# A change to a kernel

A Trainium2 kernel in raw Bass. Each change is traced through the code before it is run; then its result is given, and at the end why.

## The inputs

From the reference program:

~~~python
kernel_name = 'mk_xattn_ffn_d1_seqx_r2_d8ec2c'
~~~

The reference program's inputs, by name, type and shape:

~~~text
x: float32 [8, 100, 512]
ctx_1024: float32 [8, 722, 512]
L0_xattn_in_proj_w: float32 [1536, 512]
L0_xattn_in_proj_b: float32 [1536]
L0_xattn_out_proj_w: float32 [512, 512]
L0_xattn_out_proj_b: float32 [512]
L0_xattn_wq: float32 [512, 512]
L0_xattn_bq: float32 [512]
L0_xattn_wk: float32 [512, 512]
L0_xattn_bk: float32 [512]
L0_xattn_wv: float32 [512, 512]
L0_xattn_bv: float32 [512]
L0_xattn_w1: float32 [2048, 512]
L0_xattn_b1: float32 [2048]
L0_xattn_w2: float32 [512, 2048]
L0_xattn_b2: float32 [512]
L0_xattn_g1: float32 [512]
L0_xattn_be1: float32 [512]
L0_xattn_g2: float32 [512]
L0_xattn_be2: float32 [512]
L0_xattn_g3: float32 [512]
L0_xattn_be3: float32 [512]
L0_ffn_Wg: float32 [512, 8]
L0_ffn_w1: float32 [512, 2048]
L0_ffn_w2: float32 [2048, 512]
~~~

## The kernel

This version passes the check below. Parts that the changes do not touch are left out, as marked.

~~~python
from contextlib import ExitStack
import concourse.bass as bass
from concourse import mybir
F32 = mybir.dt.float32
F32R = mybir.dt.float32r
ALU = mybir.AluOpType
ACT = mybir.ActivationFunctionType
AX = mybir.AxisListType
P = 128
B, T, D = 8, 100, 512
M = 722
FF = 2048
# ... lines 13 to 15 left out
HB = B // 2
KC = D // P
# ... lines 18 to 24 left out
EPS = 1e-5
# ... lines 26 to 99 left out
def build(nc, x, ctxt, ctxn, wvo, wts, consts, g3, be3, out):
    with ExitStack() as ctx:
        def sem(name):
            return ctx.enter_context(nc.semaphore(name))
# ... lines 104 to 160 left out
        WS = [sb("WS%d" % i, r, o + 8192, [P, KC, D]) for i, (r, o) in enumerate(wat[:3])]
        mid = sb("mid", "R5", 20480, [P, 2, HALF])
        VH, VL = [sb(name, "R4", o, [P, KC, D], F32R) for name, o in (("VH", 0), ("VL", 8192))]
        OH, OL = [sb(name, "R1", o, [P, KC, D], F32R) for name, o in (("OH", 0), ("OL", 8192))]
        VR, OR = [sb(name, "R2", o, [P, KC, D]) for name, o in (("VR", 0), ("OR", 8192))]
        off = [0]
        def small(name, shape, dt=F32):
            size = 4
            for s in shape[1:]:
                size *= s
            t = sb(name, "C", off[0], shape, dt)
            off[0] += (size + 31) // 32 * 32
            return t
        ident = small("ident", [P, P])
        cst = small("cst", [P, C_ALL])
        u_o = sb("u_o", "R2", 16384, [P, D])
        u_q = sb("u_q", "R2", 25600, [P, D])
        u_k = sb("u_k", "R2", 27648, [P, D])
        gv = small("gv", [P, 2 * KC])
        qk = small("qk", [P, KC])
        qks = small("qks", [P, 1])
        ones1 = small("ones1", [P, 1])
        wgS = small("wgS", [P, KC, 2 * NE], F32R)
        vob = small("vob", [P, KC])
        bnst = small("bnst", [T, B, 6])
        mv = small("mv", [T, B, 2])
        veps = small("veps", [T, HB])
        rstd = small("rstd", [T, B])
        nmr = small("nmr", [T, B])
        nhalf = small("nhalf", [T, HB])
        smx = small("smx", [T, B])
        snb = small("snb", [T, B])
        ssum = small("ssum", [T, B])
        srec = small("srec", [T, B])
        cshift = small("cshift", [T, B])
        gl, gtop, gexp = [sb(name, "R5", o, [T, B, NE]) for name, o in (("gl", 7296), ("gtop", 7552), ("gexp", 7808))]
        gsm = small("gsm", [T, 8, B])
        assert off[0] <= 2976, off[0]
# ... lines 199 to 205 stand in the diff
        weights_loaded = sem("weights_loaded")
        ct_loaded = [sem("ct_loaded0"), sem("ct_loaded1")]
        cn_loaded = [sem("cn_loaded0"), sem("cn_loaded1"), sem("cn_loaded2")]
        xres_loaded = sem("xres_loaded")
        gb_loaded = sem("gb_loaded")
        stored = sem("stored")
        tails_stored = sem("tails_stored")
        pool_init = sem("pool_init")
        pads_set = sem("pads_set")
        pool_step = sem("pool_step")
        rstd_ready = sem("rstd_ready")
        xres_ready = sem("xres_ready")
        w_high = sem("w_high")
        w_low = sem("w_low")
        w_low_pool = sem("w_low_pool")
        w0_low = sem("w0_low")
        wk_low_pool = sem("wk_low_pool")
        v_high, v_low = sem("v_high"), sem("v_low")
        o_high, o_low = sem("o_high"), sem("o_low")
        o_low_pool = sem("o_low_pool")
        vo_made = sem("vo_made")
        vo_high, vo_low = sem("vo_high"), sem("vo_low")
        vo_bias, vob_ready = sem("vo_bias"), sem("vob_ready")
        ct_high, ct_low = sem("ct_high"), sem("ct_low")
        cn_high, cn_low = sem("cn_high"), sem("cn_low")
        cn_low_pool = sem("cn_low_pool")
        small_high, small_low = sem("small_high"), sem("small_low")
        gemm_done = sem("gemm_done")
        act_evac, dve_evac = sem("act_evac"), sem("dve_evac")
        dve_step = sem("dve_step")
        stats_ready = sem("stats_ready")
        nmr_ready = sem("nmr_ready")
        tok_ready = sem("tok_ready")
        to_tok = sem("to_tok")
        to_feat = sem("to_feat")
        x_affine = sem("x_affine")
        x_high, x_ready = sem("x_high"), sem("x_ready")
        s_scores, s_max, s_exp, s_norm = sem("s_scores"), sem("s_max"), sem("s_exp"), sem("s_norm")
# ... lines 244 to 301 left out
            ks, es = [(0, 0), (2, 0), (2, D // 2), (0, D // 2)][i]
            return [w[SLOT[n]][:, ks:ks + 2, es:es + D // 2] for w in (WH, WL, WS)]
        def raw_block(ks, es):
            return WR[:, 2 * ks:2 * ks + 2, es * D // 2:(es + 1) * D // 2]
        def sums(t):
            lo, whole = [w[0][:, 2 * t:2 * t + 2, :] if t < 3 else w[1][:, :, :] for w in (TL, TS)]
            return TH[:, 2 * t:2 * t + 2, :], lo, whole
        def product(n, i, e):
            return gemm_count(n, 0, 2 * i + e)
        operand = {}
        for n in range(NU):
            operand[n] = (XH, XL)
        operand[U_VO] = (QH, QL)
        operand[U_CV] = (AH, AL)
        for j in range(NF):
            operand[U_F + 2 * j + 1] = operand[U_M + 2 * j + 1] = (AH, AL)
        def wait_operand(eng, n, h, k):
            if n in (U_Q, U_K):
                eng.wait_ge(x_ready, KC * h + k + 1)
            elif n == U_VO:
                eng.wait_ge(s_att_low, KC * h + k + 1)
            elif n == U_A:
                eng.wait_ge(x_ready, 8 + KC * h + k + 1)
            elif n == U_CV:
                eng.wait_ge(c_attT_low, HB * (h + 1))
            elif n >= U_F and (n - U_F) % 2:
                eng.wait_ge(dve_evac, dve_count(n - 1, h, k))
            elif n < U_M:
                eng.wait_ge(x_ready, 16 + KC * h + k + 1)
            else:
                eng.wait_ge(x_ready, 24 + KC * h + k + 1)
        block = ctx.enter_context(nc.Block())
        @block.sync
        def _(sp):
            def load_x(i):
                sp.dma_start(tok[0:TA, 2 * i:2 * i + 2, :], x[2 * i:2 * i + 2, 0:TA].rearrange("b t d -> t b d")
                             ).then_inc(x_loaded[i], 16)
            def load_x_tail(h):
# ... lines 340 to 347 stand in the diff
            load_x(0)
            load_x(1)
            load_vo(2)
            load_vo(3)
            sp.dma_start(WR[:, 0:2, :], wts[0, :, 0:2, :]).then_inc(w0_loaded, 16)
            sp.dma_start(WR[:, 2:KC, :], wts[0, :, 2:KC, :]).then_inc(weights_loaded, 16)
            load_x_tail(1)
            load_x(2)
            load_x(3)
            sp.dma_start(cst[:, :], consts).then_inc(consts_loaded, 16)
            sp.dma_start(WRK[:, :, :], wts[1]).then_inc(wk_loaded, 16)
            def load_weights(n):
                i = LOADED.index(n)
                if n == S_CQ:
                    wait_w_low(sp, U_Q, KC - 1)
                    wait_w_low(sp, U_Q, KC // 2 - 1)
                elif LOADED[i - 1] in STRASSEN:
                    at = STRASSEN.index(LOADED[i - 1])
                    sp.wait_ge(block_sum, 4 * (at + 1))
                    sp.wait_ge(block_low, 7 * at + 3)
                else:
                    wait_w_low(sp, LOADED[i - 1], KC - 1)
                if n == S_CK:
                    sp.wait_ge(u_q_ready, 1)
                elif n == U_CV:
                    sp.wait_ge(u_k_ready, 1)
                sp.dma_start(WR[:, :, :], wts[i]).then_inc(weights_loaded, 16)
            def load_ct(b):
                for i in range(2):
                    if b >= 1:
                        sp.wait_ge(ct_low, 2 * (b - 1) + i + 1)
                    sp.dma_start(ctR[:, 2 * i:2 * i + 2, :],
                                 ctxt[b, 2 * P * i:2 * P * (i + 1), :].rearrange("(k p) m -> p k m", p=P)
                                 ).then_inc(ct_loaded[i], 16)
            def load_cn(b):
                if b == 0:
                    wait_w_low(sp, U_K, KC // 2 - 1)
                    wait_w_low(sp, U_K, KC - 1)
                for i in range(3):
                    if b >= 1:
                        wait_cn_low(sp, b - 1, i)
                    if b == 0 and i == 2:
                        sp.wait_ge(pads_set, 1)
                    full = 2 if i < 2 else 1
                    sp.dma_start(cnR[:, 2 * i:2 * i + full, :],
                                 ctxn[b, 2 * P * i:2 * P * i + full * P, :].rearrange("(c p) d -> p c d", p=P)
                                 ).then_inc(cn_loaded[i], 16)
                    if i == 2:
                        rows = (MC - 1) * P
                        sp.dma_start(cnR[0:MLA, MC - 1, :], ctxn[b, rows:rows + MLA, :]).then_inc(cn_loaded[i], 16)
                        sp.dma_start(cnR[MLA:ML, MC - 1, :], ctxn[b, rows + MLA:M, :]).then_inc(cn_loaded[i], 16)
# ... lines 399 to 403 left out
            load_weights(U_CV)
            load_cn(1)
            load_ct(2)
            load_weights(U_F)
            load_ct(3)
            for b in range(B):
                if b + 2 < B:
                    load_cn(b + 2)
                if b + 4 < B:
                    load_ct(b + 4)
            load_weights(U_F + 1)
            load_weights(U_F + 2)
            sp.wait_ge(block_sum, 4)
            sp.wait_ge(c_attT, B)
            sp.dma_start(tok[0:TA, :, :], x[:, 0:TA].rearrange("b t d -> t b d")).then_inc(xres_loaded, 16)
            sp.dma_start(tok[TA:T, :, :], x[:, TA:T].rearrange("b t d -> t b d")).then_inc(xres_loaded, 16)
            sp.dma_start(g3b[:, :], g3.partition_broadcast(P)).then_inc(gb_loaded, 16)
            sp.dma_start(be3b[:, :], be3.partition_broadcast(P)).then_inc(gb_loaded, 16)
            for n in range(U_F + 3, NU):
                load_weights(n)
            def store(b, a, c):
                sp.dma_start(out[b:b + 2, 0:TA, a:c].rearrange("b t d -> t b d"),
                             outb[0:TA, b:b + 2, a:c]).then_inc(stored, 16)
            last = (KC - 1) * P
            for b in range(0, HB, 2):
                sp.wait_ge(out_ready, b + 2)
                store(b, 0, D)
            for b in range(HB, B, 2):
                sp.wait_ge(out_ready, b + 2)
                store(b, 0, last)
            for b in range(HB, B, 2):
                sp.wait_ge(out_ready, HB + b + 2)
                store(b, last, D)
            sp.wait_ge(stored, 16 * 6)
            sp.wait_ge(tails_stored, 16 * 3)
        @block.gpsimd
        def _(pool):
            pool.memset(ident[:, :], 0.0).then_inc(pool_step, 1)
# ... lines 442 to 458 stand in the diff
                for k in chunks:
                    pool.wait_ge(w_high, KC * WHOLE.index(n) + k + 1)
                    pool.tensor_tensor(WL[SLOT[n]][:, k, :], WR[:, k, :], raw(WH[SLOT[n]][:, k, :]),
                                       ALU.subtract).then_inc(w_low_pool, 1)
            def split_cn(b, i):
                pool.wait_ge(cn_high, 3 * b + i + 1)
                pool.tensor_tensor(cnL[:, 2 * i:2 * i + 2, :], cnR[:, 2 * i:2 * i + 2, :],
                                   raw(cnH[:, 2 * i:2 * i + 2, :]), ALU.subtract).then_inc(cn_low_pool, 1)
            def split_o(k):
                pool.wait_ge(o_high, k + 1)
                pool.tensor_tensor(OL[:, k, :], OR[:, k, :], raw(OH[:, k, :]), ALU.subtract).then_inc(o_low_pool, 1)
            def sum_blocks(n):
                pool.wait_ge(weights_loaded, 16 * LOADED.index(n))
                if BEFORE[n] is None:
                    pool.wait_ge(c_attT, B)
                    pool.wait_ge(ct_low, 2 * B)
                else:
                    pool.wait_ge(gemm_done, gemm_through(BEFORE[n]))
                if n == U_F + 4:
                    pool.wait_ge(gemm_done, gemm_through(U_F + 2))
                done = 4 * STRASSEN.index(n)
                a11, a12, a21, a22 = raw_block(0, 0), raw_block(1, 0), raw_block(0, 1), raw_block(1, 1)
                s2, s3, s1, s4 = [blocks(n, i)[2] for i in range(3, 7)]
                pool.tensor_tensor(s1, a21, a22, ALU.add).then_inc(block_sum, 1)
                pool.wait_ge(block_sum, done + 1)
                pool.tensor_tensor(s2, s1, a11, ALU.subtract).then_inc(block_sum, 1)
                pool.wait_ge(block_sum, done + 2)
                pool.tensor_tensor(s4, a12, s2, ALU.subtract).then_inc(block_sum, 1)
                pool.tensor_tensor(s3, a11, a21, ALU.subtract).then_inc(block_sum, 1)
            def sum_features(f):
                if f == 0:
                    pool.wait_ge(x_ready, 24)
                else:
                    pool.wait_ge(x_copied, 2 * KC)
                b11, b21 = XF[0][:, 0:2, :], XF[0][:, 2:4, :]
                b12, b22 = XF[1][:, 0:2, :], XF[1][:, 2:4, :]
                t2, t3, t4, t1 = [sums(t)[2] for t in range(4)]
                pool.tensor_tensor(t1, b12, b11, ALU.subtract).then_inc(feature_sum, 1)
# ... lines 497 to 535 left out
            for b in range(B):
                pool.tensor_tensor(tok[:, b, :], tok[:, b, :], be3b[0:T, :], ALU.add).then_inc(xres_ready, 1)
# ... lines 538 to 548 left out
        def _(pe):
# ... lines 550 to 641 left out
            def to_features(i, h, tiles):
                pe.wait_ge(tok_ready, 8 * i + HB * (h + 1))
                if i == 0 and h == 1:
                    pe.wait_ge(vo_low, KC)
                first = 0 if i == 0 and h == 0 else 4
                for k in range(KC):
                    for j in range(HB):
                        mm = pe.transpose(ps[:, first + k, j * T:(j + 1) * T], tiles[:, j, k * P:(k + 1) * P],
                                          ident[0:T, 0:T])
                    mm.then_inc(to_feat, 1)
            def to_tokens(i, h, n, src, chunks=range(KC)):
                for k in chunks:
                    pe.wait_ge(dve_evac, dve_count(n, h, k))
                    if (i, h, k) == (4, 1, KC - 1):
                        pe.wait_ge(out_ready, 2 * HB)
                    for j in range(HB):
                        if (i, h, k, j) == (4, 1, KC - 1, HB // 2):
                            pe.wait_ge(dve_evac, dve_count(n, h, k) + 1)
                        if k:
                            pass
                        elif i == 2 and h == 0:
                            pe.wait_ge(*((c_exp, B) if j < 2 else (c_probT_low, B)))
                        elif i == 4 and h == 1:
                            pe.wait_ge(out_ready, j + 1)
                        elif h == 1:
                            pe.wait_ge(x_ready, 8 * i + j + 1)
                            if i == 3:
                                pe.wait_ge(x_copied, j + 1)
                        else:
                            pe.wait_ge(x_ready, 8 * min(i, 4))
                        mm = pe.transpose(ps[0:T, 4 + j, k * P:(k + 1) * P], src[h][:, k, j * T:(j + 1) * T],
                                          ident[:, :])
                        if k == KC - 1 or (i, h, k) == (4, 1, KC - 2):
                            mm.then_inc(to_tok, 1)
            def self_scores(h):
                pe.wait_ge(act_evac, act_count(U_K, h, KC - 1))
                pe.wait_ge(x_ready, 2 * KC)
                for j in range(HB):
                    cols = slice(j * T, (j + 1) * T)
                    for k in range(KC):
# ... lines 682 to 691 stand in the diff
                if k % 2 == 0:
                    pe.wait_ge(o_low, k // 2 + 1)
                else:
                    pe.wait_ge(o_low_pool, k // 2 + 1)
                for e in range(KC):
                    mm = pe.matmul(ps[:, 4 + e, :], VH[:, k, e * P:(e + 1) * P], OL[:, k, :], start=False,
                                   stop=(k == KC - 1))
                    if k == KC - 1:
                        mm.then_inc(vo_made, 1)
            def combine_bias():
                pe.wait_ge(x_ready, 2 * KC)
                pe.wait_ge(u_o_ready, 1)
                for e in range(KC):
                    mm = pe.matmul(ps[:, 7, e:e + 1], u_o[:, e * P:(e + 1) * P], ones1[:, :], start=True, stop=True)
                mm.then_inc(vo_bias, 1)
            def combine_cross(k):
                wait_w_low(pe, S_CQ, k)
                wait_w_low(pe, S_CK, k)
                qh, ql = WH[SLOT[S_CQ]], WL[SLOT[S_CQ]]
                kh, kl = WH[SLOT[S_CK]], WL[SLOT[S_CK]]
                if k == 0:
                    pe.wait_ge(gv_ready, 2)
                for e in range(KC):
                    if k == 0:
                        pe.wait_ge(dve_evac, dve_count(U_VO, 1, e))
                    dst, cols = ps[:, e, :], slice(e * P, (e + 1) * P)
                    pe.matmul(dst, qh[:, k, cols], kh[:, k, :], start=(k == 0), stop=False)
                    pe.matmul(dst, qh[:, k, cols], kl[:, k, :], start=False, stop=False)
                    mm = pe.matmul(dst, ql[:, k, cols], kh[:, k, :], start=False, stop=(k == KC - 1))
                    if k == KC - 1:
                        mm.then_inc(qk_made, 1)
            def combine_cross_bias(g, u, ready):
                pe.wait_ge(ready, 1)
                pe.wait_ge(dve_evac, dve_count(U_VO, 0, g))
                pe.wait_ge(s_att_low, KC + g + 1)
                for e in range(KC):
                    mm = pe.matmul(ps[:, g, HALF + e:HALF + e + 1], u[:, e * P:(e + 1) * P], ones1[:, :],
                                   start=True, stop=True)
# ... lines 730 to 793 left out
                    wait_cn_low(pe, b, c // 2)
                    ph, pl = ptH[b % 2][:, c * T:(c + 1) * T], ptL[b % 2][:, c * T:(c + 1) * T]
                    pe.matmul(ps[0:T, 2, :], ph, cnH[:, c, :], start=(c == 0), stop=False)
                    pe.matmul(ps[0:T, 2, :], ph, cnL[:, c, :], start=False, stop=False)
                    pe.matmul(ps[0:T, 2, :], pl, cnH[:, c, :], start=False,
                              stop=(c == MC - 1)).then_inc(c_chunk, 1)
            def cross_attend_transpose(b):
                pe.wait_ge(c_att_sb, b + 1)
                if b == 0:
                    pe.wait_ge(dve_evac, dve_count(U_A, 1, 3))
                else:
                    pe.wait_ge(c_attT_low, b)
                for k in range(KC):
                    mm = pe.transpose(ps[:, 3, k * T:(k + 1) * T], utok[:, b % 2, k * P:(k + 1) * P],
                                      ident[0:T, 0:T])
                mm.then_inc(c_attT, 1)
            def gate_rows(h):
                pe.wait_ge(x_ready, 32)
                pe.wait_ge(x_copied, 2 * KC)
                for k in range(KC):
                    pe.matmul(ps[0:2 * NE, 4 + h, 0:HALF], wgS[:, k, :], half(XH, h, k), start=(k == 0), stop=False)
                    mm = pe.matmul(ps[0:2 * NE, 4 + h, 0:HALF], wgS[:, k, :], half(XL, h, k), start=False,
                                   stop=(k == KC - 1))
                mm.then_inc(g_rows, 1)
            def gate_columns():
                pe.wait_ge(g_rows_sb, 2)
                for b in range(B):
                    mm = pe.transpose(ps[0:T, 6, 2 * NE * b:2 * NE * (b + 1)], glog[:, b * T:(b + 1) * T],
                                      ident[0:2 * NE, 0:2 * NE])
                mm.then_inc(g_cols, 1)
            def units(stretch):
                for n, h in stretch:
                    if n not in STRASSEN:
                        unit(n, h)
                    elif h == 0:
                        strassen(n)
            tiles = [tok[:, 0:HB, :], tok[:, HB:B, :]]
            tiles2 = [tok2[:, 0:HB, :], tok2[:, HB:B, :]]
# ... lines 832 to 842 stand in the diff
            unit(U_K, 0, [1, 2, 3])
            unit(U_Q, 1)
            self_scores(0)
            unit(U_K, 1)
            self_prob_transpose(0)
            combine_bias()
            self_scores(1)
            self_attend(0)
            unit(U_VO, 0, [0, 1, 2])
            self_prob_transpose(1)
            unit(U_VO, 0, [3])
            self_attend(1)
            to_tokens(1, 0, U_VO, XS)
            unit(U_VO, 1, [0])
            combine_cross_bias(1, u_q, u_q_ready)
            unit(U_VO, 1, [1])
            combine_cross_bias(2, u_k, u_k_ready)
            unit(U_VO, 1, [2])
            to_features(1, 0, tiles[0])
            unit(U_VO, 1, [3])
            combine_cross(0)
            to_tokens(1, 1, U_VO, XS)
            combine_cross(1)
            combine_cross(2)
            combine_cross(3)
            to_features(1, 1, tiles[1])
            unit(U_A, 0)
            unit(U_A, 1, [0])
            cross_scores(0)
            unit(U_A, 1, [1])
            key_bias_columns()
            unit(U_A, 1, [2, 3])
            cross_prob_transpose(0)
            cross_scores(1)
            for b in range(B):
                cross_attend(b)
                if b + 1 < B:
                    cross_prob_transpose(b + 1)
# ... lines 881 to 924 left out
        def _(act):
# ... lines 926 to 1020 left out
            def normalise(i, h, dst):
                act.wait_ge(nmr_ready, 2 * i + h + 1)
                for j in range(HB // 2, HB):
                    b = HB * h + j
                    src = tok[:, b, :] if i in (0, 3) else ps[0:T, 4 + j, :]
                    act.activation(dst[:, j, :], src, ACT.Identity, bias=nmr[:, b:b + 1],
                                   scale=rstd[:, b:b + 1]).then_inc(tok_ready, 1)
# ... lines 1028 to 1049 left out
                act.wait_ge(s_max, h + 1)
                for j in range(HB):
                    b = HB * h + j
                    ex = act.activation(sprob[h][:, j, :], ps[0:T, 4 + h, j * T:(j + 1) * T], ACT.Exp,
                                        bias=snb[:, b:b + 1], scale=SCALE, accum_out=ssum[:, b:b + 1])
                ex.then_inc(s_exp, 1)
            def self_probT(h):
                act.wait_ge(s_probT, h + 1)
                act.activation(sprobT[h][:, :, :].rearrange("p a b -> p (a b)"), ps[0:T, 6 + h, 0:HALF],
                               ACT.Copy).then_inc(s_probT_sb, 1)
            def self_attended(h):
                for k in range(KC):
                    act.wait_ge(s_att, KC * h + k + 1)
                    act.activation(half(QH, h, k), ps[:, k, 0:HALF], ACT.Copy).then_inc(s_att_high, 1)
            def cross_exp(b):
                act.wait_ge(c_max, b + 1)
                if b >= 2:
                    act.wait_ge(c_probT, b - 1)
                act.activation(prob[b % 2][:, 0:M].rearrange("p (i m) -> p i m", i=2), ps[0:T, 4:6, 0:MH],
                               ACT.Exp, bias=snb[:, b:b + 1], scale=SCALE,
                               accum_out=ssum[:, b:b + 1]).then_inc(c_exp, 1)
            def cross_probT(b):
                act.wait_ge(c_probT, b + 1)
                if b >= 2:
                    act.wait_ge(c_chunk, MC * (b - 1))
                act.activation(ptH[b % 2][:, :].rearrange("p (i m) -> p i m", i=2), ps[:, 6:8, 0:3 * T],
                               ACT.Copy).then_inc(c_probT_high, 1)
            def cross_attended(b):
                act.wait_ge(c_chunk, MC * (b + 1))
                act.wait_ge(c_rec, b + 1)
                if b >= 2:
                    act.wait_ge(c_attT, b - 1)
                act.activation(utok[:, b % 2, :], ps[0:T, 2, :], ACT.Copy,
                               scale=srec[:, b:b + 1]).then_inc(c_att_sb, 1)
            def cross_attendedT(b):
                act.wait_ge(c_attT, b + 1)
                act.activation(tokens(AH, b), ps[:, 3, 0:KC * T].rearrange("p (k t) -> p k t", k=KC),
                               ACT.Copy).then_inc(c_attT_high, 1)
# ... lines 1088 to 1100 stand in the diff
            split_weights(U_Q, 2)
            split_weights(U_Q, 3)
            for e in range(KC):
                act.wait_ge(vo_made, e + 1)
                act.activation(WH[SLOT[U_VO]][:, e, :], ps[:, 4 + e, :], ACT.Copy).then_inc(vo_high, 1)
            act.wait_ge(consts_loaded, 16)
            act.activation(wgS[:, :, 0:NE], cst[:, C_WG:C_ALL].rearrange("p (k e) -> p k e", k=KC),
                           ACT.Copy).then_inc(small_high, 1)
            for k in range(KC):
                split_weights(U_K, k)
            unit(U_Q, 0, [0, 1, 2])
            normalise(0, 1, tiles[1])
            unit(U_Q, 0, [3])
            unit(U_K, 0, [0])
            norm_features(0, 1)
            unit(U_K, 0, [1, 2, 3])
            split_ct(0, 0)
            unit(U_Q, 1)
            self_exp(0)
            split_ct(0, 1)
            unit(U_K, 1)
            self_probT(0)
            self_exp(1)
            self_attended(0)
            unit(U_VO, 0, [0, 1, 2])
            self_probT(1)
            unit(U_VO, 0, [3])
            self_attended(1)
            normalise(1, 0, tiles[0])
            norm_features(1, 0)
            split_cn(0, 0)
            split_cn(0, 1)
            normalise(1, 1, tiles[1])
            split_cn(0, 2)
            act.wait_ge(qk_made, KC)
            for e in range(KC):
                act.activation(WH[SLOT[U_A]][:, e, :], ps[:, e, :], ACT.Copy).then_inc(qk_high, 1)
            norm_features(1, 1)
# ... lines 1139 to 1170 left out
            normalise(2, 0, xn[0])
# ... lines 1172 to 1178 left out
            normalise(2, 1, xn[1])
# ... lines 1180 to 1183 left out
            normalise(3, 0, tiles2[0])
# ... lines 1185 to 1190 left out
            normalise(3, 1, tiles2[1])
# ... lines 1192 to 1218 left out
        def _(dve):
            steps = [0]
            def settle(ins):
                steps[0] += 1
                ins.then_inc(dve_step, 1)
                dve.wait_ge(dve_step, steps[0])
# ... lines 1225 to 1237 left out
            def unit(n, h, groups=range(KC)):
                for e in groups:
# ... lines 1240 to 1245 left out
                    if kind == "split":
                        dve.scalar_tensor_tensor(out=half(AL, h, e), in0=src, scalar=gv[:, e:e + 1],
                                                 in1=raw(half(AH, h, e)), op0=ALU.add,
# ... lines 1249 to 1255 left out
                    elif kind == "down_residual":
                        dve.scalar_tensor_tensor(out=half(acc, h, e), in0=src,
                                                 scalar=cst[:, C_B2 + e:C_B2 + e + 1], in1=half(XF, h, e),
                                                 op0=ALU.add, op1=ALU.add).then_inc(dve_evac, 1)
                    elif kind == "residual":
                        col = C_CBV
                        bias = vob[:, e:e + 1] if n == U_VO else cst[:, col + e:col + e + 1]
                        settle(dve.scalar_tensor_tensor(out=half(XS, h, e), in0=src,
                                                        scalar=bias,
                                                        in1=raw(half(XH, h, e)), op0=ALU.add, op1=ALU.add))
                        dve.tensor_tensor(half(XS, h, e), half(XS, h, e), raw(half(XL, h, e)),
                                          ALU.add).then_inc(dve_evac, 1)
                    elif kind == "down_first":
                        dve.tensor_copy(half(acc, h, e), src).then_inc(dve_evac, 1)
                    elif kind == "down_add":
                        dve.wait_ge(dve_evac, dve_count(n - 2, h, e))
                        dve.tensor_tensor(half(acc, h, e), src, half(acc, h, e), ALU.add).then_inc(dve_evac, 1)
# ... lines 1273 to 1290 left out
            def strassen(n):
                at = STRASSEN.index(n)
                def add(i, e, dst, other, done, op=ALU.add, col=None):
# ... lines 1294 to 1297 left out
                    if col is not None and KINDS[n] == "relu_bias":
                        col += C_B1 + KC * ((n - U_F) // 2)
                        dve.scalar_tensor_tensor(out=dst, in0=src, scalar=cst[:, col:col + 1], in1=other,
                                                 op0=ALU.add, op1=op).then_inc(done, 1)
# ... lines 1302 to 1309 left out
                for e in range(2):
                    dve.wait_ge(first_copied, 2 * at + e + 1)
                    add(1, e, half(AT, 0, e), mid[:, e, :], before_relu, col=e)
# ... lines 1313 to 1316 left out
                for e in range(2):
                    add(2, e, mid[:, e, :], mid[:, e, :], two_summed)
                low(0)
                low(1)
                for e in range(2):
                    dve.wait_ge(two_summed, 2 * at + e + 1)
                    add(3, e, half(AT, 1, 2 + e), mid[:, e, :], three_summed)
                for e in range(2):
                    dve.wait_ge(three_summed, 2 * at + e + 1)
                    add(4, e, half(AT, 0, 2 + e), half(AT, 1, 2 + e), before_relu, ALU.subtract, 2 + e)
                low(2)
                low(3)
                for e in range(2):
                    add(5, e, mid[:, e, :], mid[:, e, :], four_summed)
                    add(5, e, half(AT, 1, 2 + e), half(AT, 1, 2 + e), before_relu, col=2 + e)
                low(4)
                low(5)
                for e in range(2):
                    dve.wait_ge(four_summed, 2 * at + e + 1)
                    add(6, e, half(AT, 1, e), mid[:, e, :], before_relu, col=e)
                low(6)
                low(7)
            def units(stretch):
                for n, h in stretch:
                    if n not in STRASSEN:
                        unit(n, h)
                    elif h == 0:
                        strassen(n)
            def bias_product(u, w, col, n, ready, chunks=range(KC)):
                for k in chunks:
                    if n is not None:
                        dve.wait_ge(w_high, KC * WHOLE.index(n) + k + 1)
                    b = cst[:, col + k:col + k + 1]
                    if k == 0:
                        ins = dve.tensor_scalar(u[:, :], w[:, 0, :], b, None, ALU.mult)
                    else:
                        ins = dve.scalar_tensor_tensor(out=u[:, :], in0=w[:, k, :], scalar=b, in1=u[:, :],
                                                       op0=ALU.mult, op1=ALU.add)
                    if k < KC - 1:
                        settle(ins)
                    else:
                        ins.then_inc(ready, 1)
            def statistics(h, before, js=range(HB)):
                for j in js:
                    b = HB * h + j
                    if before is None:
                        if j % 2 == 0:
                            dve.wait_ge(x_loaded[b // 2], 16)
                        if j == 0:
                            dve.wait_ge(x_tail[h], 16)
                        st = dve.bn_stats(bnst[:, b, :], tok[:, b, :])
                    else:
                        dve.wait_ge(to_tok, before + j + 1)
                        st = dve.bn_stats(bnst[:, b, :], ps[0:T, 4 + j, :])
                if js[-1] < HB - 1:
                    return
# ... lines 1373 to 1379 stand in the diff
                dve.scalar_tensor_tensor(out=nmr[:, cols], in0=mv[:, cols, 0], scalar=-1.0, in1=rstd[:, cols],
                                         op0=ALU.mult, op1=ALU.mult).then_inc(nmr_ready, 1)
                for j in range(HB // 2):
                    b = HB * h + j
                    src = tok[:, b, :] if i in (0, 3) else ps[0:T, 4 + j, :]
                    dve.tensor_scalar(dst[:, j, :], src, mv[:, b, 0:1], rstd[:, b:b + 1], ALU.subtract,
                                      ALU.mult).then_inc(tok_ready, 1)
            def affine_features(i, h, chunks=(1, 3)):
                gc, bc = (C_G1, C_E1) if i == 1 else (C_G2, C_E2)
                for k in chunks:
                    dve.wait_ge(to_feat, 8 * i + KC * h + (KC if i == 2 else k + 1))
                    dve.tensor_scalar(half(XT if i == 1 else XF, h, k), ps[:, 4 + k, 0:HALF], cst[:, gc + k:gc + k + 1],
                                      cst[:, bc + k:bc + k + 1], ALU.mult, ALU.add).then_inc(x_affine, 1)
            def norm_features(i, h, chunks=range(KC)):
                for k in chunks:
                    dve.wait_ge(x_high, 8 * i + KC * h + k + 1)
                    if i == 1:
                        key_product(h, k)
                    src = (half(XT if i == 1 else XF, h, k) if i in (1, 2) else
                           ps[:, k if (i, h) == (0, 0) else 4 + k, 0:HALF])
                    dve.tensor_tensor(half(XL, h, k), src, raw(half(XH, h, k)), ALU.subtract).then_inc(x_ready, 1)
            def key_vector(i, g):
                dve.wait_ge(gv_made, i if i else 2)
                dve.wait_ge(gemm_done, gemm_count(U_VO, 1, g))
                dve.tensor_copy(gv[:, KC * i:KC * (i + 1)], ps[:, g, HALF:HALF + KC]).then_inc(gv_ready, 1)
            def key_product(h, k):
                key = gv[:, KC + k:KC + k + 1]
                if k == 0:
                    if h == 0:
                        dve.wait_ge(gv_ready, 1)
                    dve.tensor_scalar(keyX[h][:, :], half(XT, h, 0), key, qks[:, 0:1], ALU.mult,
                                      ALU.add).then_inc(key_step, 1)
                    return
                dve.wait_ge(key_step, (KC - 1) * h + k)
                dve.scalar_tensor_tensor(out=keyX[h][:, :], in0=half(XT, h, k), scalar=key, in1=keyX[h][:, :],
                                         op0=ALU.mult, op1=ALU.add
                                         ).then_inc(key_step if k < KC - 1 else key_ready, 1)
            def self_max(h):
                dve.wait_ge(s_scores, h + 1)
                settle(dve.tensor_reduce(smx[:, HB * h:HB * (h + 1)],
# ... lines 1420 to 1422 left out
            def self_normalise(h):
                dve.wait_ge(s_exp, h + 1)
                settle(dve.reciprocal(srec[:, HB * h:HB * (h + 1)], ssum[:, HB * h:HB * (h + 1)]))
# ... lines 1426 to 1434 left out
            def cross_max(b):
                dve.wait_ge(c_scores, b + 1)
                settle(dve.tensor_reduce(smx[:, b:b + 1], ps[0:T, 4:6, 0:MH], AX.XY, ALU.max))
                settle(dve.tensor_scalar(smx[:, b:b + 1], smx[:, b:b + 1], cshift[:, b:b + 1], -SCALE, ALU.add,
                                         ALU.mult))
                dve.scalar_tensor_tensor(out=snb[:, b:b + 1], in0=cshift[:, b:b + 1], scalar=SCALE,
                                         in1=smx[:, b:b + 1], op0=ALU.mult, op1=ALU.add).then_inc(c_max, 1)
# ... lines 1442 to 1453 left out
            def last_scale(h, js):
                dve.wait_ge(stats_ready, 7 + 2 * h)
                dve.wait_ge(gb_loaded, 32)
                for j in js:
                    b = HB * h + j
                    z = dve.scalar_tensor_tensor(out=tok2[:, b, :], in0=ps[0:T, 4 + j, :], scalar=mv[:, b, 0:1],
                                                 in1=g3b[0:T, :], op0=ALU.subtract, op1=ALU.mult)
                settle(z)
            def last_residual(h, js):
                dve.wait_ge(rstd_ready, 6 + 2 * h + 1)
                dve.wait_ge(xres_ready, HB * (h + 1))
                for j in js:
                    b = HB * h + j
                    z = dve.scalar_tensor_tensor(out=tok[:, b, :], in0=tok2[:, b, :], scalar=rstd[:, b:b + 1],
                                                 in1=tok[:, b, :], op0=ALU.mult, op1=ALU.add)
                settle(z)
            def last_norm(h, first, second, third):
# ... lines 1471 to 1483 left out
                normalise(3, h, tiles2[h])
# ... lines 1485 to 1487 left out
            def gate_top():
                dve.wait_ge(g_cols, 1)
                cols = ps[0:T, 6, 0:2 * B * NE].rearrange("p (b e) -> p b e", b=B)
                settle(dve.tensor_copy(gl[:, :, :], cols[:, :, 0:NE]))
                settle(dve.tensor_tensor(gl[:, :, :], cols[:, :, NE:2 * NE], gl[:, :, :], ALU.add))
                for b in range(B):
                    tp = dve.max(gtop[:, b, :], gl[:, b, :])
                settle(tp)
# ... lines 1496 to 1498 left out
            def gate_weights():
                dve.wait_ge(g_exp, 1)
                settle(dve.tensor_reduce(gsm[:, 1, :], gexp[:, :, :], AX.X, ALU.add))
                settle(dve.reciprocal(gsm[:, 2, :], gsm[:, 1, :]))
                settle(dve.tensor_tensor(gsm[:, 3, :], gsm[:, 0, :], gsm[:, 2, :], ALU.mult))
                settle(dve.tensor_tensor(gsm[:, 4, :], gsm[:, 2, :], gsm[:, 3, :], ALU.add))
                settle(dve.tensor_scalar(gsm[:, 4, :], gsm[:, 4, :], F32_EPS, None, ALU.max))
                settle(dve.reciprocal(gsm[:, 5, :], gsm[:, 4, :]))
                settle(dve.tensor_tensor(gsm[:, 2, :], gsm[:, 2, :], gsm[:, 5, :], ALU.mult))
                settle(dve.tensor_tensor(gsm[:, 3, :], gsm[:, 3, :], gsm[:, 5, :], ALU.mult))
                dve.tensor_tensor(gsm[:, 6, :], gsm[:, 2, :], gsm[:, 3, :], ALU.add).then_inc(g_weight, 1)
            def finish(h, chunks, before):
                dve.wait_ge(g_weight, 1)
                cols = slice(chunks[0] * P, (chunks[-1] + 1) * P)
                for j in range(HB):
                    b = HB * h + j
                    dve.wait_ge(to_tok, before + j + 1)
                    dve.scalar_tensor_tensor(out=outb[:, b, cols], in0=ps[0:T, 4 + j, cols],
                                             scalar=gsm[:, 6, b:b + 1], in1=tok[:, b, cols], op0=ALU.mult,
                                             op1=ALU.add).then_inc(out_ready, 1)
            tiles = [tok[:, 0:HB, :], tok[:, HB:B, :]]
            tiles2 = [tok2[:, 0:HB, :], tok2[:, HB:B, :]]
            def split_v(k):
                dve.wait_ge(v_high, k + 1)
                dve.tensor_tensor(VL[:, k, :], VR[:, k, :], raw(VH[:, k, :]), ALU.subtract).then_inc(v_low, 1)
            def split_o(k):
                dve.wait_ge(o_high, k + 1)
                dve.tensor_tensor(OL[:, k, :], OR[:, k, :], raw(OH[:, k, :]), ALU.subtract).then_inc(o_low, 1)
# ... lines 1527 to 1532 left out
            normalise(0, 0, tiles[0])
# ... lines 1534 to 1546 left out
            normalise(0, 1, tiles[1])
# ... lines 1548 to 1554 left out
            bias_product(u_o, OR, C_BV, None, u_o_ready)
            settle(dve.tensor_tensor(qk[:, :], cst[:, C_CBQ:C_CBQ + KC], cst[:, C_CBK:C_CBK + KC], ALU.mult))
            dve.tensor_reduce(qks[:, 0:1], qk[:, :], AX.X, ALU.add).then_inc(qks_ready, 1)
# ... lines 1558 to 1562 left out
            dve.tensor_tensor(vob[:, :], ps[:, 7, 0:KC], cst[:, C_BO:C_BO + KC], ALU.add).then_inc(vob_ready, 1)
# ... lines 1564 to 1576 left out
            normalise(1, 0, tiles[0])
# ... lines 1578 to 1589 left out
            normalise(1, 1, tiles[1])
# ... lines 1591 to 1630 left out
            normalise(2, 0, xn[0])
# ... lines 1632 to 1639 left out
            normalise(2, 1, xn[1])
# ... lines 1641 to 1660 left out
            for c in range(2):
                cols = slice(c * HALF // 2, (c + 1) * HALF // 2)
                dve.wait_ge(gemm_done, gemm_count(NU - 1, 1, KC - 1) + c)
                dve.tensor_tensor(acc[1][:, KC - 1, cols], ps[:, KC - 1 if c == 0 else 0, cols],
                                  acc[1][:, KC - 1, cols], ALU.add).then_inc(dve_evac, 1)
# ... lines 1666 to 1668 left out
def kernel(**inputs):
# ... lines 1670 to 1678 left out
    wvo = np.ascontiguousarray(np.stack([block(ipw[2 * D:3 * D]), block(a["L0_xattn_out_proj_w"].T)]))
# ... lines 1680 to 1689 left out
    arrays = {
# ... lines 1691 to 1693 left out
        "wvo_in": wvo,
# ... lines 1695 to 1705 left out
~~~

## The check

Each version is built for the chip and then run in the instruction-level simulator with its race detector on. The run must end, and the outputs must be finite and agree with the reference within bounds. A version can fail by a data race, a semaphore race, a deadlock, NaN or inf, wrong values, a read of memory that it has not written, or a refusal by the build. The simulator fills memory that was never written with NaN and refuses most reads of bytes that still belong to an earlier tile. The race detector takes semaphore waits and drains, with what follows from them, as order. Queue order serves between TensorE's matmuls and transposes, except in the row-tile case below; on another engine it does not order a compute instruction's write after an earlier compute instruction's read, whatever the distance. It also counts as data races, when nothing orders them, two engines on one PSUM bank and 32-partition quadrant, reads included; two matmuls from different row tiles of one tiling mode into one bank and quadrant; and two Pool instructions in which different Q7 cores both read or both write the same 16 partitions, the cores being counted from each operand's start partition. A wait on an engine's compute instruction covers its earlier compute instructions. Most reads of SBUF or PSUM bytes last written under another tensor's name are refused, padding included.

## Change 1, to the kernel above

~~~diff
--- before.py
+++ after.py
@@ -199,7 +199,8 @@
         ps = ctx.enter_context(nc.psum_tensor("ps", [P, 8, 512], F32))
         x_loaded = [sem("x_loaded%d" % i) for i in range(4)]
         x_tail = [sem("x_tail0"), sem("x_tail1")]
-        vo_loaded = [sem("vo_loaded%d" % k) for k in range(KC)]
+        v_loaded = [sem("v_loaded%d" % k) for k in range(KC)]
+        o_loaded = [sem("o_loaded%d" % k) for k in range(KC)]
         w0_loaded = sem("w0_loaded")
         wk_loaded = sem("wk_loaded")
         consts_loaded = sem("consts_loaded")
@@ -340,8 +341,8 @@
                 bs = slice(HB * h, HB * (h + 1))
                 sp.dma_start(tok[TA:T, bs, :], x[bs, TA:T].rearrange("b t d -> t b d")).then_inc(x_tail[h], 16)
             def load_vo(k):
-                sp.dma_start(VR[:, k, :], wvo[0, :, k, :]).then_inc(vo_loaded[k], 16)
-                sp.dma_start(OR[:, k, :], wvo[1, :, k, :]).then_inc(vo_loaded[k], 16)
+                sp.dma_start(VR[:, k, :], wvo[0, :, k, :]).then_inc(v_loaded[k], 16)
+                sp.dma_start(OR[:, k, :], wvo[1, :, k, :]).then_inc(o_loaded[k], 16)
             load_vo(0)
             load_vo(1)
             load_x_tail(0)
@@ -442,17 +443,12 @@
             pool.wait_ge(pool_step, 1)
             pool.affine_select(out=ident[:, :], in_=ident[:, :], compare_op=ALU.not_equal, fill=1.0, base=0,
                                pattern=[[-1, P]], channel_multiplier=1).then_inc(pool_step, 1)
-            pool.memset(nhalf[:, :], -0.5)
-            pool.wait_ge(pool_step, 2)
+            pool.memset(nhalf[:, :], -0.5).then_inc(pool_step, 1)
+            pool.wait_ge(pool_step, 3)
             pool.memset(ones1[:, :], 1.0).then_inc(pool_init, 1)
             pool.memset(cnR[:, MC - 1, :], 0.0).then_inc(pads_set, 1)
             def inverse_deviation(i, h):
                 pool.wait_ge(stats_ready, i + 1)
-                if i >= 1:
-                    pool.wait_ge(rstd_ready, i)
-                pool.tensor_scalar(veps[:, :], mv[:, HB * h:HB * (h + 1), 1], EPS, None,
-                                   ALU.add).then_inc(pool_step, 1)
-                pool.wait_ge(pool_step, i + 3)
                 pool.tensor_tensor(rstd[:, HB * h:HB * (h + 1)], veps[:, :], nhalf[:, :],
                                    ALU.pow).then_inc(rstd_ready, 1)
             def split_weights(n, chunks=range(KC)):
@@ -682,10 +678,11 @@
                         mm = pe.matmul(ps[0:T, 4 + h, cols], qT[h][:, k, cols], kT[h][:, k, cols],
                                        start=(k == 0), stop=(k == KC - 1))
                 mm.then_inc(s_scores, 1)
-            def combine_weights(k):
+            def combine_high(k):
                 pe.wait_ge(o_high, k + 1)
                 for e in range(KC):
                     pe.matmul(ps[:, 4 + e, :], VH[:, k, e * P:(e + 1) * P], OH[:, k, :], start=(k == 0), stop=False)
+            def combine_low(k):
                 pe.wait_ge(v_low, k + 1)
                 for e in range(KC):
                     pe.matmul(ps[:, 4 + e, :], VL[:, k, e * P:(e + 1) * P], OH[:, k, :], start=False, stop=False)
@@ -832,11 +829,12 @@
             pe.wait_ge(pool_init, 1)
             for _ in range(WARM_UP):
                 pe.matmul(ps[:, 3, 0:P], ident[:, :], ident[:, :], start=True, stop=True)
-            combine_weights(0)
-            combine_weights(1)
-            combine_weights(2)
+            for k in range(KC - 1):
+                combine_high(k)
+                combine_low(k)
+            combine_high(KC - 1)
             to_features(0, 0, tiles[0])
-            combine_weights(3)
+            combine_low(KC - 1)
             unit(U_Q, 0)
             unit(U_K, 0, [0])
             to_features(0, 1, tiles[1])
@@ -1088,13 +1086,13 @@
             tiles = [tok[:, 0:HB, :], tok[:, HB:B, :]]
             tiles2 = [tok2[:, 0:HB, :], tok2[:, HB:B, :]]
             def split_vo(k):
-                act.wait_ge(vo_loaded[k], 32)
+                act.wait_ge(v_loaded[k], 16)
                 act.activation(VH[:, k, :], VR[:, k, :], ACT.Copy).then_inc(v_high, 1)
+                act.wait_ge(o_loaded[k], 16)
                 act.activation(OH[:, k, :], OR[:, k, :], ACT.Copy).then_inc(o_high, 1)
             for k in range(KC):
                 split_vo(k)
-                if k == 2:
-                    normalise(0, 0, tiles[0])
+            normalise(0, 0, tiles[0])
             split_weights(U_Q, 0)
             split_weights(U_Q, 1)
             norm_features(0, 0)
@@ -1373,7 +1371,9 @@
                 settle(st)
                 for j in range(HB):
                     ag = dve.bn_aggr(mv[:, HB * h + j, :], bnst[:, HB * h + j, :])
-                ag.then_inc(stats_ready, 1)
+                settle(ag)
+                dve.tensor_scalar(veps[:, :], mv[:, HB * h:HB * (h + 1), 1], EPS, None,
+                                  ALU.add).then_inc(stats_ready, 1)
             def normalise(i, h, dst):
                 dve.wait_ge(rstd_ready, {0: h, 1: 2 + h, 2: 4 + h, 3: 7 + 2 * h}[i] + 1)
                 cols = slice(HB * h, HB * (h + 1))
~~~

### Trace

1. The hunks, in order.
   - Semaphores: `vo_loaded[k]` becomes `v_loaded[k]` and `o_loaded[k]`, four semaphores more.
   - Sync: VR chunk k increments `v_loaded[k]`, OR chunk k increments `o_loaded[k]`.
   - Pool: the `nhalf` memset now increments `pool_step`, and the wait rises from 2 to 3. `inverse_deviation` loses its `rstd_ready` wait, the `veps` write and the `pool_step` wait.
   - PE: `combine_weights` is split into `combine_high` and `combine_low` (PSUM banks 4 to 7). The call order changes only around `to_features(0, 0)`.
   - ACT: `split_vo` waits per tensor, and `normalise(0, 0)` moves after all four chunks.
   - DVE: `statistics` settles `bn_aggr` and writes `veps`, which carries the `stats_ready` increment.

2. Load semaphores. Each new one receives a single DMA's 16 and is waited at 16. The Trainium skill's DMA page says that only the full 16 means all data landed and that two DMAs in flight should not share a semaphore, so the wait is exact. k=0: ACT waits `v_loaded[0]`, writes VH, waits `o_loaded[0]`, writes OH. k=3 is alike. The printed semaphores number under the 256 on the core, of which some are reserved, even with four more.

3. Does some reader of OR rely on the old joint wait of 32? Formerly `v_high` at 4 implied that OR[3] had landed. Now it implies only VR[3] and OR[0..2]. Both printed `split_o` helpers, on DVE and Pool, wait `o_high` at k+1, and that ACT instruction follows the `o_loaded[k]` wait. The remaining reader is DVE's `bias_product(u_o, OR, C_BV, None, u_o_ready)`, with `n` None and so no wait of its own. It reads OR[3].

4. Continuing with OR[3]. ACT's feature splits `norm_features(0, 0)` come after `split_vo(3)` in ACT's order, so an `x_high` wait on DVE covers the `o_loaded[3]` wait. DVE's `norm_features(0, 0)` waits `x_high` at 1 to 4 and supplies the `x_ready` needed by `unit(U_Q, 0)`. The call is in unprinted lines. ACT runs `unit(U_Q, 0, [0, 1, 2])` before its `normalise(0, 1)`, and PE runs `unit(U_Q, 0)` before `to_features(0, 1)`, so an early DVE position before `bias_product` is the natural one. No printed line exposes OR[3].

5. Pool initialisation. `pool_step` goes to 1 (ident memset), 2 (affine_select), 3 (`nhalf`). The wait at 3 equals all the increments, so no subset can meet it. It orders `nhalf` before the later `pow` reads, replacing the old wait at i+3. `pool_init` still comes after ident. No later printed `pool_step` threshold remains.

6. `veps` producer. `settle(ag)` makes DVE wait for `bn_aggr` before `tensor_scalar` reads `mv[:, HB*h:HB*(h+1), 1]`, shape [100, 4], into `veps` [100, 4]. This closes the same-engine read-after-write that the skill's VectorE page warns about. The operands are fp32 in SBUF with an immediate EPS. Pool waits `stats_ready` at i+1, which is now the increment of the `veps` write, so its first read sees written bytes.

7. Can DVE overwrite the single `veps` buffer while Pool still reads the previous one? Pool's reader increments `rstd_ready`, so DVE must have waited `rstd_ready` at i before write i.
   - Write 2 (i=1): DVE's `normalise(0, 0)` waits `rstd_ready` at 1. The completing `statistics(1, None)` is unprinted; x pairs 2 and 3 are loaded late, and 13 lines lie between the two normalise calls. A partial call returns before touching `veps`.
   - Write 3: its statistics wait `to_tok`, for which PE waits `x_ready` at 8, hence after `normalise(0, 1)`, which waited at 2.
   - Write 4: `to_tokens(1, 1)` waits `x_ready` at 9 and up, produced after `normalise(1, 0)`, which waited at 3. Writes 5 and 6 repeat this with 16 and 17 and up.
   - Write 7 follows `x_ready` at 24, after `normalise(2, 1)`. The eighth needs `last_residual(0, ...)`, which waits at 7. The ninth needs `x_ready` at 25 and up, after `normalise(3, 0)`, which waited at 8. The tenth follows `last_residual(1, ...)`, at 9.
   
   The only place resting on an unprinted call is write 2.

8. The removed `rstd_ready` wait also ordered Pool's repeated writes of `rstd`. Index 0 and index 2 write columns 0 to 3. Index 2 waits `stats_ready` at 3, posted by DVE after its `rstd_ready` wait at 1, so the first write had completed. Indices 6 and 7 write the same columns: `stats_ready` at 8 follows DVE's wait at 7. DVE's reads of `rstd` precede the later `stats_ready` increment in its queue and are covered. ACT's reads in `normalise` feed `tok_ready`, then PE and the next statistics; the deleted wait never ordered those.

9. DVE waits on `stats_ready` in `last_scale` at 7 and 9. One increment per completed call is kept, and the new instruction follows the settled `bn_aggr`. `settle` keeps its own Python count, so `dve_step` thresholds shift together.

10. PE order. For k=0, `combine_high(0)` waits `o_high` at 1; ACT wrote VH[0] earlier, so both operands are ready. It opens each of banks 4 to 7 with `start=True`. `combine_low(0)` waits `v_low` and `o_low`, then accumulates. k=1 and k=2 keep the old sequence. At k=3 only the high product precedes `to_features(0, 0)`, which writes banks 0 to 3, so its transposes cannot clear the bits of banks 4 to 7. The PSUM page limits that clearing to the written bank. `combine_low(3)` finishes with `stop` and `vo_made`. All twelve products per bank remain.

11. Deadlock? PE's `o_high` at 4 now stands before the transposes. ACT posts it before `normalise(0, 0)`, needing only loads that sync issues without a wait, so neither `nmr_ready` nor `to_feat` is in its path. PE's `combine_low(2)` still precedes the transposes as before, and `v_low` at 4 is still awaited after them. Pool's `split_o` needs only `o_high`, which now comes earlier. DVE's `normalise(0, 0)` needs `rstd_ready` at 1, and Pool no longer waits for anything except `stats_ready` there. No cycle forms.

12. Weighing. No certain fault is found. The riskiest new access is DVE's second `veps` write against Pool's first `veps` read, closed by `dve.wait_ge(rstd_ready, ...)` in `normalise(0, 0)` provided that the second completing `statistics` follows it; next is the OR[3] read in `bias_product`. The arithmetic is unchanged, so the forecast is a pass.

Verdict before the run: it passes the check (chance of passing: 86 in 100).

### Result

The version passed the check. It also gave the right result on a Trainium2 chip.

## Why change 1 passed

A near version failed with a data race:

~~~text
RaceCondition: Single-core race (core 0)
READ(nhalf_151) without proper synchronization with prior op WRITE(nhalf_151) which is Pool instruction #8, but this READ is only synchronized with Pool instructions through #7.
Prior Instruction I-348 :  PL Memset out=[dt.float32@nhalf_151_set:[[4, 100], [1, 4]]] mode=Const constant=3204448256 
Current Instruction I-355 :  PL TensorTensor wait:S[stats_ready]>=1 out=[dt.float32@rstd_149_set:[[8, 100], [1, 4]]] in=[dt.float32@veps_148_set:[[4, 100], [1, 4]], dt.float32@nhalf_151_set:[[4, 100], [1, 4]]] op=AluOpType.pow  update:S[rstd_ready]++1
~~~

From that version to this one:

~~~diff
--- before.py
+++ after.py
@@ -444,6 +444,6 @@
             pool.affine_select(out=ident[:, :], in_=ident[:, :], compare_op=ALU.not_equal, fill=1.0, base=0,
                                pattern=[[-1, P]], channel_multiplier=1).then_inc(pool_step, 1)
-            pool.memset(nhalf[:, :], -0.5)
-            pool.wait_ge(pool_step, 2)
+            pool.memset(nhalf[:, :], -0.5).then_inc(pool_step, 1)
+            pool.wait_ge(pool_step, 3)
             pool.memset(ones1[:, :], 1.0).then_inc(pool_init, 1)
             pool.memset(cnR[:, MC - 1, :], 0.0).then_inc(pads_set, 1)
~~~

The easiest place to break is the read of `nhalf` in Pool's `pow`. Before the change, the `nhalf` memset incremented nothing. What covered it was the later `veps` `tensor_scalar` on Pool, which incremented `pool_step`, with `pool.wait_ge(pool_step, i + 3)` before the `pow`. For i = 0 that wait is 3: two from the set-up and one from the `tensor_scalar`. A wait on that instruction also covers earlier Pool instructions, by the check's own rule.

The change moves the `veps` write to DVE and deletes that wait. The near version kept `pool.wait_ge(pool_step, 2)`, which reaches only the `affine_select`. Its message says so: the memset I-348 is Pool instruction #8, and the `pow` I-355 is synchronized only through #7. Its own wait, `stats_ready` at 1, says nothing about the Pool memset.

Here the memset carries `.then_inc(pool_step, 1)` and Pool waits for 3. Three increments exist, so all three must have completed before any `pow`.

The moved `veps` data is ordered too: `settle(ag)` precedes the DVE read of `mv`, and `stats_ready` is now incremented by the `veps` write itself. Reuse of `veps` relies on DVE's earlier `rstd_ready` waits; the calls in left-out lines are not visible, but the detector reported no race.

The trace in hindsight. The forecast was right. Step 5 decided it: it counts `pool_step` to 3 and says the new wait replaces the old one at i+3, which is what the near run confirms. Steps 6 and 7 cover the moved `veps` write.

Step 7 is false in "The only place resting on an unprinted call is write 2": writes 8 and 10 depend on the order inside `last_norm`, whose body is partly left out. It is also wrong that write 5 repeats the pattern with `x_ready` at 16: for i = 2 and h = 0, `to_tokens` waits `c_exp` or `c_probT_low` at `B` instead, so any order through `x_ready` there is indirect. Write 6 does wait `x_ready` at 17 and up.

Step 4 rested on left-out DVE calls, with a guess at "the natural one". The pass settles, for the simulator, its OR[3] doubt and the `veps` reuse. Step 12 ranked the `veps` reuse as riskiest, while the near failure lay in `nhalf`.

To carry over. When a producer moves to another engine and its same-engine wait is deleted, list every earlier instruction that the wait also covered, such as a constant's memset with no increment, and find the line that now orders each one.
